# A change to a kernel

A Trainium2 kernel in raw Bass. Each change is traced through the code before it is run; then its result is given, and at the end why.

## The inputs

From the reference program:

~~~python
kernel_name = 'mk_adaln_d1_jaxref_r8_2682d9'
_drawn_inputs = setup_inputs
def setup_inputs(seed: int=0):
    np.random.seed(seed)
    _w = jnp.asarray
    def _L0_attn_setup():
        import jax, jax.numpy as jnp
        import numpy as np
        DIM_IN, DIM_K, DIM_V, NH = (128, 128, 128, 16)
        DK, DV = (DIM_K // NH, DIM_V // NH)
        key = jax.random.key(seed)
        kx, kq, kk, kv = jax.random.split(key, 4)
        x = jax.random.normal(kx, (4, 256, DIM_IN), dtype=jnp.float32)
        Wq = jax.random.normal(kq, (DIM_K, DIM_IN), dtype=jnp.float32) / np.sqrt(DIM_IN)
        Wk = jax.random.normal(kk, (DK, DIM_IN), dtype=jnp.float32) / np.sqrt(DIM_IN)
        Wv = jax.random.normal(kv, (DV, DIM_IN), dtype=jnp.float32) / np.sqrt(DIM_IN)
        return {'x': x, 'Wq': Wq, 'Wk': Wk, 'Wv': Wv}
    _L0_attn_in = _L0_attn_setup()
    def _L0_ffn_setup():
        import jax, jax.numpy as jnp
        import numpy as np
        TOP_K = 2
        key = jax.random.key(seed)
        ks = jax.random.split(key, 6)
        B, T, H, E, F = (2, 256, 128, 8, 512)
        s = 0.02
        return {'hidden_states': jax.random.normal(ks[0], (B, T, H), dtype=jnp.float32), 'router_w': jax.random.normal(ks[1], (E, H), dtype=jnp.float32) * s, 'w1': jax.random.normal(ks[2], (E, F, H), dtype=jnp.float32) * s, 'b1': jax.random.normal(ks[3], (E, F), dtype=jnp.float32) * s, 'w2': jax.random.normal(ks[4], (E, H, F), dtype=jnp.float32) * s, 'b2': jax.random.normal(ks[5], (E, H), dtype=jnp.float32) * s}
    _L0_ffn_in = _L0_ffn_setup()
    _L0_c = _w((lambda *s: np.random.randn(*s).astype(np.float32) * 0.05)(8, 128))
    _L0_wmod = _w((lambda *s: np.random.randn(*s).astype(np.float32) * 0.05)(128, 6 * 128) * 128 ** (-0.5))
    _d = {'L0_attn_x': _L0_attn_in['x'], 'L0_attn_Wq': _L0_attn_in['Wq'], 'L0_attn_Wk': _L0_attn_in['Wk'], 'L0_attn_Wv': _L0_attn_in['Wv'], 'L0_ffn_router_w': _L0_ffn_in['router_w'], 'L0_ffn_w1': _L0_ffn_in['w1'], 'L0_ffn_b1': _L0_ffn_in['b1'], 'L0_ffn_w2': _L0_ffn_in['w2'], 'L0_ffn_b2': _L0_ffn_in['b2'], 'L0_c': _L0_c, 'L0_wmod': _L0_wmod}
    _x0 = _d['L0_attn_x']
    _d['L0_attn_x'] = jax.random.normal(jax.random.fold_in(jax.random.key(seed), 1), (8, 512, 128), dtype=_x0.dtype)
    del _x0
    return _d
def setup_inputs(seed=0):
    import zlib
    import numpy as np
    out = dict(_drawn_inputs(seed))
    spreads = {}
    factors = {'L0_ffn_router_w': 6.366,
     'L0_ffn_w1': 6.052,
     'L0_ffn_b1': 8.0,
     'L0_ffn_w2': 5.951,
     'L0_ffn_b2': 8.0}
    for name, (base, spread) in spreads.items():
        noise = np.random.default_rng([zlib.crc32(name.encode()), seed]).standard_normal(out[name].shape)
        drawn = base * np.exp(spread * noise) if base else spread * noise
        out[name] = jnp.asarray(drawn.astype(out[name].dtype))
    for name, factor in factors.items():
        out[name] = (out[name] * factor).astype(out[name].dtype)
    return out
~~~

## The kernel

This version passes the check below. Parts that the changes do not touch are left out, as marked.

~~~python
import math
import concourse.bass as bass
# ... lines 3 to 9 stand in the diff
AX = mybir.AxisListType
B, S, D = 8, 512, 128
NH, DK = 16, 8
T = S // 128
NT = B * T
E, F = 8, 512
FC = F // 128
TS = 128
# ... lines 18 to 22 left out
CAP = B * S + TS
LISTS = 2 * E
ROW = D + 16
G = 4
NG = NH // G
SCALE = DK ** -0.5
EPS = 1e-5
# ... lines 30 to 44 stand in the diff
FROM_ZERO = "routed0 routed1 scattered0 scattered1 scattered2 scattered3 scattered4 scattered5 scattered6 scattered7 \
    scattered8 scattered9 scattered10 scattered11 scattered12 scattered13 scattered14 scattered15"
class Chain:
    def __init__(self, eng, sem, at=0, passed=None):
        self.eng, self.sem, self.at, self.passed = eng, sem, at, passed
    def link(self, ins):
        ins.then_inc(self.sem, 1)
        self.at = self.at + 1
# ... lines 53 to 66 stand in the diff
    out_rows = out.rearrange("b s d -> (b s) d")
    ctx = ExitStack()
    with ctx:
        def sb(name, shape, dt=FP32):
            return ctx.enter_context(nc.sbuf_tensor(name, shape, dt))
        semaphores = {name: ctx.enter_context(nc.semaphore(name)) for name in (SEMAPHORES + FROM_ZERO).split()}
        sem = semaphores.get
        X = sb("X", [128, NT, D])
        consts = sb("consts", [128, CONSTS])
        ident, before, ones = (consts[:, 128 * n:128 * (n + 1)] for n in range(3))
# ... lines 77 to 80 left out
        rw = sb("rw", [D, QUAD])
        wm = sb("wm", [D, 6 * D])
        W1 = sb("W1", [128, E, F + FC + D])
        W2 = sb("W2", [128, E, FC, D])
# ... lines 85 to 92 left out
        zero = sb("zero", [128, 1])
# ... lines 94 to 101 stand in the diff
        LOADED = 3 * 16
        c_loaded, loaded, experts_loaded = sem("c_loaded"), sem("loaded"), sem("experts_loaded")
        x_arrived = [sem(f"x_arrived{c}") for c in range(XC)]
        passed, dve_own, silu_exp, silu_done = sem("passed"), sem("dve_own"), sem("silu_exp"), sem("silu_done")
        mod_own, diag_done = sem("mod_own"), sem("diag_done")
# ... lines 107 to 126 stand in the diff
            mean, var, tmp = mean[:, tiles], var[:, tiles], ln_tmp[:, tiles]
            own.link(own.eng.tensor_tensor(tmp, even, odd, ALU.subtract))
# ... lines 129 to 165 left out
        diag = sb("diag", [D, B, 4, D])
        P = [sb(f"P{p}", [128, G, S]) for p in (0, 1)]
        EARLIER, MIDDLE, LATER = slice(0, NT // XC), slice(NT // XC, NT // 2), slice(NT // 2, NT)
        def carved(tensor, order, at, *shape):
            flat = tensor[:].rearrange(order)
            flat = flat if flat.dtype == FP32 else flat.bitcast(FP32)
            part = flat[:, at:at + math.prod(shape)]
            if len(shape) == 2:
                part = part.rearrange("p (a b) -> p a b", a=shape[0])
            if len(shape) == 3:
# ... lines 176 to 193 stand in the diff
        IN_TURN = (KEYS_VALUES, QUERIES)
        WIDE = (S, 128)
        ON_POOL, ON_VECTOR = (0, 1), (2, 3)
        VECTOR_FIRST = 4
        def by_vector(b):
            return range(T) if b < VECTOR_FIRST else ON_VECTOR
# ... lines 200 to 202 left out
            return 4 * (1 - b % 2)
# ... lines 204 to 224 stand in the diff
                eng.tensor_scalar(xn[b % 2][:, t, :], X[:, n, :], ln_mean[:, n:n + 1], ln_rstd[:, n:n + 1],
                                  ALU.subtract, ALU.mult).then_inc(done, 1)
        def prepare_sync(eng):
            rows = x.rearrange("b (t p) d -> p (b t) d", p=128)
# ... lines 229 to 252 stand in the diff
            own.link(eng.tensor_scalar(scales, scales, 1.0, None, ALU.add))
# ... lines 254 to 261 left out
            for b in range(VECTOR_FIRST, B):
                eng.wait_ge(var_done, known(b))
                eng.wait_ge(xT_done, START + b - 1)
                normalize(eng, b, xn_done, ON_POOL)
            eng.wait_ge(loaded, START + LOADED)
            eng.wait_ge(lo_done, START + 2 * B)
            for b in range(0, B, 2):
                shape = [D, 2, 4, D]
# ... lines 270 to 282 stand in the diff
                eng.wait_ge(xT_done, START + b + 1)
                eng.wait_ge(proj_done, START + b - 1)
                nc.scalar.activation(hT[b % 2], bank(front(b)), ACT.Identity, bias=mod_T[:, 0, b:b + 1],
                                     scale=mod_T[:, 1, b:b + 1]).then_inc(hT_done, 1)
            def hi(b):
# ... lines 288 to 311 stand in the diff
            eng.wait_ge(var1_done, START + 8)
# ... lines 313 to 319 stand in the diff
                    eng.wait_ge(var1_done, START + 16)
# ... lines 321 to 347 stand in the diff
            eng.memset(zero[:], 0.0).then_inc(const_set, 1)
            arrived_stats(eng, EARLIER)
            eng.wait_ge(silu_exp, START + 1)
            own.link(eng.tensor_scalar(silu_den[:], silu_den[:], 1.0, None, ALU.add))
            own.link(eng.reciprocal(silu_den[:], silu_den[:]))
            own.link(eng.tensor_tensor(siluT[:], silu_den[:], cT[:], ALU.mult))
# ... lines 354 to 365 stand in the diff
            normalize(eng, 0, first_xn, by_vector(0))
            normalize(eng, 1, first_xn, by_vector(1))
# ... lines 368 to 376 left out
        def prepare_tensor(eng):
            def turn_rows(b):
                eng.wait_ge(first_xn, START + sum(len(by_vector(n)) for n in range(b + 1)))
                if b >= VECTOR_FIRST:
                    eng.wait_ge(xn_done, START + (b + 1 - VECTOR_FIRST) * len(ON_POOL))
                eng.wait_ge(hT_done, START + b - 1)
                for t in range(T):
                    ins = eng.transpose(bank(front(b))[:, 128 * t:128 * (t + 1)], xn[b % 2][:, t, :], ident)
# ... lines 385 to 391 stand in the diff
                                     start=True, stop=True, tile_position=(0, QUAD * q))
                ins.then_inc(proj_done, 1)
            def turn_values(b):
                eng.wait_ge(kv_out, START + b + 1)
                eng.wait_ge(v_copied, START + b - 1)
                eng.transpose(bank(front(b) + 3)[:, 0:128], kv[b % 2], ident).then_inc(vt_done, 1)
            eng.wait_ge(c_loaded, START + 32)
            eng.wait_ge(silu_done, START + 1)
            for k in range(6):
                ins = eng.matmul(bank(7)[:, k * B:(k + 1) * B], wm[:, D * k:D * (k + 1)], siluT[:], start=True, stop=True)
# ... lines 402 to 415 left out
        less_mean, var2, root2, newton, rstd2, shift2 = (sb(n, [128, NT]) for n in ("less_mean", "var2", "root2", "newton", "rstd2", "shift2"))
        minus_half = sb("minus_half", [128, T])
# ... lines 418 to 425 stand in the diff
        gated = sb("gated", [128, T, D])
        xn2 = [carved(diag, in_diag, 512 * p, T, D) for p in (0, 1)]
        hT2 = carved(diag, in_diag, 1024, S)
# ... lines 429 to 441 left out
        four, two = sb("four", [128, 2, T, 4]), sb("two", [128, 2, T, 2])
# ... lines 443 to 457 left out
        fill_at = sb("fill_at", [1, E], I32)
        own_slot = sb("own_slot", [128, NTILES])
        XD, YD, HD, UD = 8, 16, 5, 3
# ... lines 461 to 476 stand in the diff
        X1_OPS, VAR_OPS, NEWTON_OPS, ROWS_OPS, GAP_OPS = 3, 8, 6, 3, 4
# ... lines 478 to 491 left out
        ring_full, ring_used, ring_copied, score_done, exp_done, pv_done, att_out = (
            sem(n) for n in ("ring_full", "ring_used", "ring_copied", "score_done", "exp_done", "pv_done", "att_out"))
        max_split, x1_own, var2_done, rstd2_own, xn2_done, rows_own, top_own, slot_own, meta_own, begun = (
            sem(n) for n in ("max_split", "x1_own", "var2_done", "rstd2_own", "xn2_done", "rows_own", "top_own", "slot_own",
                             "meta_own", "begun"))
        shift_loaded = [sem(f"shift_loaded{p}") for p in (0, 1)]
        regrouped = [sem(f"regrouped{p}") for p in (0, 1)]
        routed = [sem(f"routed{p}") for p in (0, 1)]
        spare_filled, filled = sem("spare_filled"), sem("filled")
# ... lines 501 to 506 left out
        recip_done, lower_set, gap_own = sem("recip_done"), sem("lower_set"), sem("gap_own")
        y_loaded = [sem(f"y_loaded{p}") for p in range(CD)]
        out_stored = [sem(f"out_stored{p}") for p in range(CD)]
        PIECES = CHUNK[1] * T
        tail_sum = sem("tail_sum")
        late_loaded = [sem(f"late_loaded{n}") for n in range(PIECES)]
# ... lines 513 to 520 stand in the diff
            b = (g - n) // NG - 1
            return b if (g - n) % NG == 0 and 0 <= b < B else None
# ... lines 523 to 556 left out
        DOWN_BANK = [6, 7]
        def ring_bank(*unit):
            return bank(LATE_BANK) if unit in LATE_UNITS else bank(4 + RING_AT[unit] % RING)
# ... lines 560 to 573 left out
        def add_attention(eng, b, parts=(0, 1, 2)):
# ... lines 575 to 585 left out
        def variance(eng, b, parts=(0, 1)):
# ... lines 587 to 611 left out
        def rows(eng, b, parts=(0, 1)):
# ... lines 613 to 633 left out
        def top_two(own, b, parts=(0, 1, 2, 3)):
# ... lines 635 to 660 left out
        def slots(own, b, parts=(0, 1, 2)):
# ... lines 662 to 758 left out
        def tiles_at(p, depth, end):
            return (end - p + depth - 1) // depth
# ... lines 761 to 771 left out
        def late_store(eng, k):
            b, t, p = late_place(2 * k)
            eng.wait_ge(tail_sum, START + CHUNK[0] - MIXED + k + 1)
            at = b * S + t * 128
# ... lines 776 to 783 left out
        with nc.Block() as block:
# ... lines 785 to 794 stand in the diff
                    if m == 0 and b >= 2:
                        wait_full(eng, "heads turned", b - 2)
                    for j in range(G):
                        at = (m * G + j) * DK
                        eng.dma_start(heads_T[b % 2][at:at + DK, :], att_u[g % 2][QUAD * j:QUAD * j + DK, :]).then_inc(regrouped[g % 2], 16)
                    eng.dma_start(sums_T[b % 2][m * G:(m + 1) * G, :], att_u[g % 2][DK:128:QUAD, :]).then_inc(regrouped[g % 2], 16)
                def fill(experts):
                    eng.wait_ge(meta_own, START + META_SPLIT + 1)
                    for e in experts:
                        at = eng.value_load(fill_at[0:1, e:e + 1], min_val=0, max_val=E * CAP - TS)
                        eng.dma_start(h_sorted[bass.ds(at, TS), :], fill_rows[TS * e:TS * (e + 1), :]).then_inc(filled, 16)
                def load_tile(t):
# ... lines 807 to 818 left out
                    at = eng.value_load(tile_row[0:1, t:t + 1], min_val=0, max_val=E * CAP + (E - 1) * TS)
# ... lines 820 to 828 left out
                def store(b):
# ... lines 830 to 832 left out
                        eng.wait_ge(tail_sum, START + b - MIXED + 1)
# ... lines 834 to 843 stand in the diff
                    b = g // NG + 1
# ... lines 845 to 851 stand in the diff
                        shift(g + 1)
# ... lines 853 to 859 stand in the diff
                    if t == XD - 2:
# ... lines 861 to 875 left out
                for p in range(CD):
                    eng.wait_ge(out_stored[p], START + sum(16 if b < CHUNK[0] else T // 2 * 16 for b in range(p, B, CD)))
            @block.tensor
            def _(eng):
                def maximum(g, s, j):
                    if g % NG == 0 and s == 0 and j == 0:
# ... lines 882 to 892 stand in the diff
                    return ins
                def turn_maxima(g):
                    wait_taken(eng, "maximum", g, T - 1, G - 1)
                    b = batch_at(g - 1, 1)
                    if b is not None:
                        for p in (0, 1):
                            eng.wait_ge(regrouped[p], START + (b + 1) * (NG // 2) * REGROUPS)
                    wait_free(eng, "maxima turned", g)
                    if b is not None:
                        sums_turned(eng, b, ring_bank("maxima turned", g)[:, 128:])
                    eng.transpose(ring_bank("maxima turned", g)[0:G * T, 0:128], neg_max[g % 2][:], ident).then_inc(ring_full, 1)
# ... lines 904 to 917 stand in the diff
                        eng.wait_ge(att_out, START + g)
                    eng.wait_ge(exp_done, START + (g * T + s) * 2 + 2)
                    for j in range(G):
                        ins = eng.matmul(bank(7)[QUAD * j:QUAD * (j + 1), :], V[buffer_of(g)][:, s, :], P[s % 2][:, j, :],
# ... lines 922 to 928 left out
                def turn_heads(b):
                    wait_free(eng, "heads turned", b)
                    for t in range(T):
                        ins = eng.transpose(ring_bank("heads turned", b)[:, 128 * t:128 * (t + 1)],
                                            heads_T[b % 2][:, 128 * t:128 * (t + 1)], ident)
# ... lines 934 to 940 stand in the diff
                    eng.wait_ge(diag_done, START + b // 2 + 1)
                    eng.matmul(bank(b % 4), ones, diag[:, b, :, :].rearrange("p k d -> p (k d)"), start=True, stop=True).then_inc(row_done, 1)
                def turn_batch(b):
                    eng.wait_ge(rows_own, START + (b + 1) * ROWS_OPS)
                    wait_free(eng, "rows turned", b)
                    for t in range(T):
                        ins = eng.transpose(ring_bank("rows turned", b)[:, 128 * t:128 * (t + 1)], hs[b % 2][:, t, 0:D], ident)
                    ins.then_inc(ring_full, 1)
                def logits(b):
                    wait_taken(eng, "rows turned", b)
                    wait_free(eng, "logits", b)
                    for t in range(T):
                        ins = eng.matmul(ring_bank("logits", b)[:, E * t:E * (t + 1)], hT2[:, 128 * t:128 * (t + 1)], rw[:, 0:E],
# ... lines 954 to 966 left out
                def up(t):
# ... lines 968 to 971 left out
                    for c in range(FC):
                        ins = eng.matmul(bank(t % UD)[:, TS * c:TS * (c + 1)], w1_now[t % HD][:, 128 * c:128 * (c + 1)], xsT[t % HD],
                                         start=True, stop=True)
                    ins.then_inc(up_done, 1)
                def down(t):
                    e = eng.value_load(tile_expert[0:1, t:t + 1], min_val=0, max_val=E - 1)
                    eng.wait_ge(gelu_done, START + (t + 1) * FC)
                    if t >= 2:
                        eng.wait_ge(y_out, START + t - 1)
                    for c in range(FC):
                        ins = eng.matmul(bank(DOWN_BANK[t % 2])[:, 0:D], hid[t % HD][:, c, :], W2[:, bass.ds(e, 1), c, :].rearrange("p a d -> p (a d)"),
# ... lines 983 to 990 stand in the diff
                        if b >= 0 and b % 3 == 0 and b // 3 < B:
                            modulation_row(b // 3)
                        maximum(g, n // G, n % G)
# ... lines 994 to 1000 stand in the diff
                            if g + 2 < GROUPS:
                                maximum(g + 2, s, j)
# ... lines 1003 to 1055 left out
            def _(eng):
# ... lines 1057 to 1075 left out
                def copy_sums(b, turned):
                    if b >= 2:
                        eng.wait_ge(recip_done, START + b - 1)
                    return nc.scalar.copy(sums[b % 2][:].rearrange("p t h -> p (t h)"), turned)
# ... lines 1080 to 1086 stand in the diff
                    nc.scalar.copy(neg_max_T[g % 2][:], ring_bank("maxima turned", g)[0:G * T, 0:128]).then_inc(ring_copied, 1)
                def sums_out(b):
                    wait_full(eng, "sums turned", b)
                    copy_sums(b, ring_bank("sums turned", b)[:, 0:T * NH]).then_inc(ring_copied, 1)
# ... lines 1091 to 1178 left out
                for n in range(PIECES):
                    b, t, p = late_place(n)
                    eng.wait_ge(late_loaded[n], START + 16)
                    nc.scalar.activation(first[p][:, t, :], y[p][:, t, 0, :], ACT.Copy,
                                         scale=weight[:, b * T + t, 0:1]).then_inc(first_done, 1)
                for k in range(T // 2, PIECES // 2):
# ... lines 1185 to 1193 stand in the diff
                        wait_taken(eng, "maxima turned", (b + 1) * NG + 2)
# ... lines 1195 to 1357 left out
                        late_weigh(2 * k + 3)
# ... lines 1359 to 1370 stand in the diff
                    eng.indirect_dma_start(y_rows, bass.IndirectOffsetOnAxis(ap=to_now[t % YD], axis=0),
# ... lines 1372 to 1424 left out
                        sum_rows(COMBINE_AT[t - 2])
# ... lines 1426 to 1440 stand in the diff
    constants = np.zeros((128, CONSTS), np.float32)
    constants[:, 0:128] = np.eye(128)
# ... lines 1443 to 1448 left out
    fill_rows = np.zeros((2 * E * TS, ROW), np.float32)
    fill_rows[:, D] = 2 * B * S - 1 + np.arange(2 * E * TS)
# ... lines 1451 to 1457 stand in the diff
        "b1_t": laid(np.asarray(L0_ffn_b1).reshape(E, FC, 128), 2, 0, 1),
        "w2_t": laid(np.asarray(L0_ffn_w2).reshape(E, D, FC, 128), 3, 0, 2, 1),
        "b2": laid(L0_ffn_b2),
# ... lines 1461 to 1467 stand in the diff
    args = [nc.dram_tensor(name, a.shape, mybir.dt.from_np(a.dtype), kind="ExternalInput").ap() for name, a in arrays.items()]
    out = nc.dram_tensor("out", (B, S, D), FP32, kind="ExternalOutput").ap()
# ... lines 1470 to 1472 left out
~~~

## The check

Each version is built for the chip and then run in the instruction-level simulator with its race detector on. The run must end, and the outputs must be finite and agree with the reference within bounds. A version can fail by a data race, a semaphore race, a deadlock, NaN or inf, wrong values, a read of memory that it has not written, or a refusal by the build. The simulator fills memory that was never written with NaN and refuses most reads of bytes that still belong to an earlier tile.

## Change 1, to the kernel above

~~~diff
--- before.py
+++ after.py
@@ -3,7 +3,7 @@
 from concourse import mybir
 from contextlib import ExitStack
 FP32 = mybir.dt.float32
-BF16 = mybir.dt.bfloat16
+F32R = mybir.dt.float32r
 I32 = mybir.dt.int32
 ALU = mybir.AluOpType
 ACT = mybir.ActivationFunctionType
@@ -30,15 +30,17 @@
 QUAD = 32
 CONSTS = 4 * 128 + E + NT + 1
 KEYS = slice(2 * DK, 3 * DK)
+HALF, PRODUCTS = 64, 4 * DK
+OPERANDS = PRODUCTS + 2
 START = 64
 SEMAPHORES = """
-    xn_done xT_done hT_done proj_done hi_done rest_done mid_done lo_done v_set v_copied ring_full ring_used ring_copied
+    xn_done xT_done hT_done proj_done hi_done lo_done v_set v_copied ring_full ring_used ring_copied
     score_done exp_done pv_done att_out xn2_done rows_own top_own slot_own meta_own begun to_set share_done
     w_copied xsT_done xsT_out up_done gelu_done down_done y_out weight_own x_arrived0 x_arrived1 x_arrived2 x_arrived3
-    batch_loaded0 batch_loaded1 stored0 stored1 stored2 stored3 stored4 stored5 shift_loaded0 shift_loaded1 regrouped0 regrouped1 spare_filled filled
+    batch_loaded0 batch_loaded1 stored0 stored1 stored2 stored3 stored4 stored5 stored6 stored7 shift_loaded0 shift_loaded1 regrouped0 regrouped1 spare_filled filled
     tile_loaded0 tile_loaded1 tile_loaded2 tile_loaded3 tile_loaded4 tile_loaded5 tile_loaded6 tile_loaded7
     y_loaded0 y_loaded1 y_loaded2 y_loaded3 out_stored0 out_stored1 out_stored2 out_stored3 c_loaded loaded experts_loaded passed
-    dve_own silu_exp silu_done mod_own diag_done mod_out col_done row_done row_out const_set op_set cleared rows_loaded
+    dve_own silu_exp silu_done mod_own diag_done mod_out col_done row_done row_out const_set op_set rows_loaded
     stat_own var_done var1_done std_done var2_done rstd2_own max_split x1_own first_done mix_own sum_done recip_done lower_set gap_own first_xn kv_out vt_done
     tail_sum late_loaded0 late_loaded1 late_loaded2 late_loaded3 late_loaded4 late_loaded5 late_loaded6 late_loaded7
 """
@@ -53,14 +55,14 @@
         self.eng.wait_ge(self.sem, START + self.at)
         if self.passed:
             self.eng.sem_inc(self.passed, 1)
-def split_in_three(own, whole, rest, part):
-    own.link(own.eng.tensor_copy(part[0], whole))
-    own.link(own.eng.tensor_tensor(rest, whole, part[0], ALU.subtract))
-    own.link(own.eng.tensor_copy(part[1], rest))
-    own.link(own.eng.tensor_tensor(part[2], rest, part[1], ALU.subtract))
-def adaln_block(nc, x, wq_t, wkv_t, router_t, w1_t, b1_t, w2_t, b2, c_t, wmod, constants, shift_rows, fill_rows, out):
-    q_parts = nc.dram_tensor("q_parts", (B, 3, DK, NH, S), BF16, kind="Internal").ap()
-    k_parts = nc.dram_tensor("k_parts", (B, 128, 3, 128), BF16, kind="Internal").ap()
+def rounded(a):
+    return a.bitcast(F32R)
+def split_in_two(own, whole, part):
+    own.link(own.eng.tensor_copy(rounded(part[0]), whole))
+    own.link(own.eng.tensor_tensor(rounded(part[1]), whole, part[0], ALU.subtract))
+def adaln_block(nc, x, wq_t, wkv_t, router_t, w1_t, b1_t, w2_t, b2, c_t, wmod, constants, fill_rows, out):
+    q_parts = nc.dram_tensor("q_parts", (B, 2, 2, DK, NH // 2, S), FP32, kind="Internal").ap()
+    k_parts = nc.dram_tensor("k_parts", (B, 128, 2, 128), FP32, kind="Internal").ap()
     v_cols = nc.dram_tensor("v_cols", (B, 128, T * QUAD), FP32, kind="Internal").ap()
     h_sorted = nc.dram_tensor("h_sorted", (E * CAP + E * TS, ROW), FP32, kind="Internal").ap()
     y_rows = nc.dram_tensor("y_rows", (2 * B * S + 2 * E * TS, D), FP32, kind="Internal").ap()
@@ -94,8 +96,8 @@
         ps = ctx.enter_context(nc.psum_tensor("ps", [128, 8 * 512], FP32))
         def bank(n, count=1):
             return ps[:, 512 * n:512 * (n + count)]
-        Q = [sb(f"Q{p}", [128, NH, S], BF16) for p in (0, 1)]
-        K = [sb(f"K{p}", [128, 2, S], BF16) for p in (0, 1)]
+        Q = [sb(f"Q{p}", [128, NH // 2, S]) for p in (0, 1)]
+        K = [sb(f"K{p}", [128, 2, S]) for p in (0, 1)]
         V = [sb(f"V{p}", [128, T, QUAD]) for p in (0, 1)]
         ln_stats = sb("ln_stats", [128, NT, 6])
         XC = 4
@@ -107,20 +109,23 @@
         mod_out = sem("mod_out")
         batch_loaded = [sem(f"batch_loaded{p}") for p in (0, 1)]
         col_done, row_done, row_out = sem("col_done"), sem("row_done"), sem("row_out")
-        const_set, op_set, cleared, rows_loaded = sem("const_set"), sem("op_set"), sem("cleared"), sem("rows_loaded")
+        const_set, op_set, rows_loaded = sem("const_set"), sem("op_set"), sem("rows_loaded")
         stat_own, var_done, var1_done, std_done = sem("stat_own"), sem("var_done"), sem("var1_done"), sem("std_done")
-        LOADS = 3 + 6 + 1
-        def load_operands(eng, b, p, loaded, begin=0, end=3):
-            for blk in range(begin, end):
-                rows = slice(QUAD * blk, QUAD * blk + 3 * DK)
-                eng.dma_start(Q[p][rows, :, :].rearrange("p h t -> p (h t)"),
-                              q_parts[b, blk].rearrange("d h t -> d (h t)")[:, None, :].to_broadcast([DK, 3, NH * S])
-                              ).then_inc(loaded[p], 16)
-                for n in (0, 1):
-                    eng.dma_start(K[p][rows, n, :].rearrange("p (q t) -> p q t", q=T),
-                                  k_parts[b].rearrange("(q c) i t -> c i q t", q=T)[KEYS].rearrange("c i q t -> (c i) q t")
+        LOADS, SET_ROWS = 4 + 8 + 1, 1 + 8 + 4
+        def shift_place(r):
+            return slice(HALF * r + PRODUCTS, HALF * r + OPERANDS)
+        def load_operands(eng, b, p, loaded, halves=(0, 1)):
+            for r in halves:
+                for i in (0, 1):
+                    at = HALF * r + 2 * DK * i
+                    eng.dma_start(Q[p][at:at + 2 * DK, :, :].rearrange("p h t -> p (h t)"),
+                                  q_parts[b, i, r].rearrange("d h t -> d (h t)")[:, None, :].to_broadcast([DK, 2, NH // 2 * S])
                                   ).then_inc(loaded[p], 16)
-            if begin == 0:
+                    for n in (0, 1):
+                        eng.dma_start(K[p][at:at + 2 * DK, n, :].rearrange("p (q t) -> p q t", q=T),
+                                      k_parts[b].rearrange("(q c) i t -> c i q t", q=T)[KEYS].rearrange("c i q t -> (c i) q t")
+                                      ).then_inc(loaded[p], 16)
+            if 0 in halves:
                 eng.dma_start(V[p][:].rearrange("p t c -> p (t c)"), v_cols[b]).then_inc(loaded[p], 16)
         def variances(own, tiles, mean, var):
             even, odd = ln_stats[:, tiles, 1], ln_stats[:, tiles, 4]
@@ -176,18 +181,22 @@
                 part = part.rearrange("p (a b c) -> p a b c", a=shape[0], b=shape[1])
             return part
         in_diag, in_parts, in_Q, in_P = "d b k e -> d (b k e)", "d s -> d s", "p h s -> p (h s)", "p h s -> p (h s)"
-        SETS, SET = 6, 3 * (S + 128)
-        all_parts = sb("parts", [D, SETS * SET], BF16)
-        q_part = [all_parts[:, SET * n:SET * n + 3 * S].rearrange("d (i s) -> d i s", i=3) for n in range(SETS)]
-        kv_part = [all_parts[:, SET * n + 3 * S:SET * (n + 1)].rearrange("d (i s) -> d i s", i=3) for n in range(SETS)]
-        vcol = [sb(f"vcol{n}", [128, T, QUAD]) for n in range(SETS)]
-        stored = [sem(f"stored{n}") for n in range(SETS)]
+        in_W1, in_W2 = "p e f -> p (e f)", "p e c d -> p (e c d)"
+        SETS, SET = 4, 2 * (S + 128)
+        HELD = F + FC + D + FC * TS + TS
+        all_parts = sb("parts", [D, max(SETS * SET, 4 * HELD)])
+        q_part = [carved(all_parts, in_parts, SET * n, 2, S) for n in range(SETS)]
+        q_part = q_part + [carved(W1, in_W1, SET * n, 2, S) for n in range(B - SETS)]
+        kv_part = [carved(all_parts, in_parts, SET * n + 2 * S, 2, 128) for n in range(SETS)]
+        kv_part = kv_part + [carved(W1, in_W1, SET * n + 2 * S, 2, 128) for n in range(B - SETS)]
+        vcol = [carved(W2, in_W2, T * QUAD * n, T, QUAD) for n in range(B)]
+        all_vcol = carved(W2, in_W2, 0, B * T, QUAD)
+        stored = [sem(f"stored{b}") for b in range(B)]
         STORES = 3 * 16
         xn = [carved(P[0], in_P, 512 * p, T, D) for p in (0, 1)]
         hT = [carved(P[0], in_P, 1024 + 512 * p, S) for p in (0, 1)]
-        rest = [carved(P[1], in_P, 1024 * p, 2, S) for p in (0, 1)]
-        xn_done, xT_done, hT_done, proj_done, hi_done, rest_done, mid_done, lo_done, v_set, v_copied = (
-            sem(n) for n in ("xn_done", "xT_done", "hT_done", "proj_done", "hi_done", "rest_done", "mid_done", "lo_done", "v_set", "v_copied"))
+        xn_done, xT_done, hT_done, proj_done, hi_done, lo_done, v_set, v_copied = (
+            sem(n) for n in ("xn_done", "xT_done", "hT_done", "proj_done", "hi_done", "lo_done", "v_set", "v_copied"))
         first_xn, kv_out, vt_done = sem("first_xn"), sem("kv_out"), sem("vt_done")
         kv = [carved(P[1], in_P, 1024 * p + 640, 128) for p in (0, 1)]
         QUERIES, KEYS_VALUES = 0, 1
@@ -204,21 +213,18 @@
         def projected(b, n):
             return bank(front(b) + 1 + n)[:, 0:WIDE[n]]
         def part(b, n, i):
-            return (q_part, kv_part)[n][b % SETS][:, i, :]
-        def rest_of(b, n):
-            return rest[b % 2][:, n, 0:WIDE[n]]
+            return (q_part, kv_part)[n][b][:, i, :]
         def arrived_stats(eng, tiles):
             for n in range(tiles.start, tiles.stop):
                 if n % (NT // XC) == 0:
                     eng.wait_ge(x_arrived[n * XC // NT], START + 16)
                 eng.bn_stats(ln_stats[:, n, :], X[:, n, :]).then_inc(stat_own, 1)
         def store(eng, b):
-            k = b % SETS
             eng.wait_ge(v_copied, START + b + 1)
-            eng.dma_start(v_cols[b], vcol[k][:].rearrange("p t c -> p (t c)")).then_inc(stored[k], 16)
+            eng.dma_start(v_cols[b], vcol[b].rearrange("p t c -> p (t c)")).then_inc(stored[b], 16)
             eng.wait_ge(lo_done, START + (b + 1) * 2)
-            eng.dma_start(q_parts[b].rearrange("i d h t -> (d h) i t"), q_part[k]).then_inc(stored[k], 16)
-            eng.dma_start(k_parts[b], kv_part[k]).then_inc(stored[k], 16)
+            eng.dma_start(q_parts[b].rearrange("i r d h t -> (r d h) i t"), q_part[b]).then_inc(stored[b], 16)
+            eng.dma_start(k_parts[b], kv_part[b]).then_inc(stored[b], 16)
         def normalize(eng, b, done, tokens):
             for t in tokens:
                 n = b * T + t
@@ -229,24 +235,27 @@
             for c in range(XC // 2, XC):
                 these = slice(c * NT // XC, (c + 1) * NT // XC)
                 eng.dma_start(X[:, these, :], rows[:, these, :]).then_inc(x_arrived[c], 16)
-            eng.wait_ge(op_set, START + 3)
+            eng.wait_ge(op_set, START + 1)
             eng.dma_start(rw[:, 0:E], router_t).then_inc(rows_loaded, 16)
-            for p in (0, 1):
-                for blk in range(3):
-                    eng.dma_start(K[p][QUAD * blk + 24:QUAD * blk + 32, 1, :], shift_rows).then_inc(rows_loaded, 16)
             store(eng, 0)
-            eng.wait_ge(cleared, START + 4)
             eng.wait_ge(stored[0], START + STORES)
             load_operands(eng, 0, 0, batch_loaded)
             for b in range(1, B):
                 store(eng, b)
+            for b in range(B):
+                eng.wait_ge(stored[b], START + STORES)
             eng.dma_start(W1[:, :, 0:F], w1_t).then_inc(experts_loaded, 16)
             eng.dma_start(W1[:, :, F:F + FC], b1_t).then_inc(experts_loaded, 16)
             eng.dma_start(W2[:], w2_t).then_inc(experts_loaded, 16)
             eng.dma_start(W1[:, :, F + FC:], b2.partition_broadcast(128)).then_inc(experts_loaded, 16)
         def prepare_gpsimd(eng):
-            for operand in (rw, K[0], K[1]):
-                eng.memset(operand[:].bitcast(I32), 0).then_inc(op_set, 1)
+            own = Chain(eng, op_set)
+            own.link(eng.memset(rw[:].bitcast(I32), 0))
+            for p in (0, 1):
+                for r in (0, 1):
+                    for n in (0, 1):
+                        own.link(eng.memset(K[p][shift_place(r), n, :], float(n)))
+                    own.link(eng.memset(Q[p][shift_place(r), :, :], 0.0))
             eng.wait_ge(mod_out, START + 1)
             own = Chain(eng, mod_own)
             scales, gates = mod_T[:, 1:5:3, :], mod_T[:, 2:6:3, :]
@@ -270,13 +279,7 @@
                 eng.tensor_tensor(diag[:, b:b + 2, :, :], ident[:, None, None, :].to_broadcast(shape),
                                   mod_T[:, 2:6, b:b + 2, None].rearrange("p k b o -> p b k o").to_broadcast(shape),
                                   ALU.mult).then_inc(diag_done, 1)
-        def quarters_of(operand, quarters):
-            words = operand[:].bitcast(FP32).rearrange("p h t -> p (h t)")
-            return [words[:, n * NH * S // 8:(n + 1) * NH * S // 8] for n in quarters]
         def prepare_scalar(eng):
-            def clear(p, quarters):
-                for part in quarters_of(Q[p], quarters):
-                    nc.scalar.activation(part, zero[:].to_broadcast(list(part.shape)), ACT.Copy).then_inc(cleared, 1)
             def deviations(tiles):
                 nc.scalar.activation(ln_rstd[:, tiles], ln_rstd[:, tiles], ACT.Sqrt, bias=eps[:]).then_inc(std_done, 1)
             def modulate(b):
@@ -288,24 +291,16 @@
                 eng.wait_ge(proj_done, START + b + 1)
                 eng.wait_ge(vt_done, START + b - 1)
                 nc.scalar.copy(kv[b % 2], projected(b, KEYS_VALUES)).then_inc(kv_out, 1)
-                eng.wait_ge(stored[b % SETS], START + b // SETS * STORES)
                 for n in IN_TURN:
-                    nc.scalar.copy(part(b, n, 0), projected(b, n)).then_inc(hi_done, 1)
-            def mid(b):
-                for order, n in enumerate(IN_TURN):
-                    eng.wait_ge(rest_done, START + b * 2 + order + 1)
-                    nc.scalar.copy(part(b, n, 1), rest_of(b, n)).then_inc(mid_done, 1)
+                    nc.scalar.copy(rounded(part(b, n, 0)), projected(b, n)).then_inc(hi_done, 1)
             eng.wait_ge(c_loaded, START + 32)
             eng.wait_ge(const_set, START + 2)
             nc.scalar.activation(silu_den[:], cT[:], ACT.Exp, bias=zero[:], scale=-1.0).then_inc(silu_exp, 1)
             nc.scalar.preload_act_table(ACT.Sqrt)
-            clear(0, (0,))
             eng.wait_ge(var_done, START + 7)
             deviations(EARLIER)
-            clear(0, (1,))
             eng.wait_ge(col_done, START + 1)
             nc.scalar.copy(mod_T[:], bank(7)[:, 0:6 * B].rearrange("p (k b) -> p k b", k=6)).then_inc(mod_out, 1)
-            clear(0, (2, 3))
             eng.wait_ge(mod_own, START + 1)
             modulate(0)
             modulate(1)
@@ -313,7 +308,6 @@
             deviations(MIDDLE)
             hi(0)
             for b in range(B):
-                mid(b)
                 if b + 2 < B:
                     modulate(b + 2)
                 if b == 0:
@@ -321,27 +315,17 @@
                     deviations(LATER)
                 if b + 1 < B:
                     hi(b + 1)
-            clear(1, range(4))
         def prepare_vector(eng):
             def take(b):
-                k = b % SETS
-                if b != 1 and b + 2 < B:
+                if b + 2 < B:
                     eng.wait_ge(var_done, known(b + 2))
                     eng.wait_ge(xT_done, START + b + 1)
                     normalize(eng, b + 2, first_xn, by_vector(b + 2))
-                eng.wait_ge(lo_done, START + (b - 1) * 2)
                 for order, n in enumerate(IN_TURN):
                     eng.wait_ge(hi_done, START + b * 2 + order + 1)
-                    eng.tensor_tensor(rest_of(b, n), projected(b, n), part(b, n, 0), ALU.subtract).then_inc(rest_done, 1)
-                if b == 0:
-                    eng.wait_ge(xT_done, START + 2)
-                    normalize(eng, 3, first_xn, by_vector(3))
-                eng.wait_ge(stored[k], START + b // SETS * STORES)
-                for order, n in enumerate(IN_TURN):
-                    eng.wait_ge(mid_done, START + b * 2 + order + 1)
-                    eng.tensor_tensor(part(b, n, 2), rest_of(b, n), part(b, n, 1), ALU.subtract).then_inc(lo_done, 1)
+                    eng.tensor_tensor(rounded(part(b, n, 1)), projected(b, n), part(b, n, 0), ALU.subtract).then_inc(lo_done, 1)
                 eng.wait_ge(vt_done, START + b + 1)
-                eng.tensor_copy(vcol[k][:, :, 0:DK],
+                eng.tensor_copy(vcol[b][:, :, 0:DK],
                                 bank(front(b) + 3)[:, 0:T * QUAD].rearrange("p (t c) -> p t c", t=T)[:, :, 0:DK]).then_inc(v_copied, 1)
             own = Chain(eng, dve_own)
             eng.memset(eps[:], EPS).then_inc(const_set, 1)
@@ -354,12 +338,10 @@
             eng.sem_inc(silu_done, 1)
             eng.wait_ge(stat_own, START + EARLIER.stop)
             variances(Chain(eng, var_done), EARLIER, ln_mean, ln_rstd)
-            for n in range(SETS):
-                eng.memset(vcol[n][:], 0.0).then_inc(v_set, 1)
-            eng.wait_ge(v_set, START + SETS)
-            for n in range(SETS):
-                eng.memset(vcol[n][:, :, DK:DK + 1], 1.0).then_inc(v_set, 1)
-            eng.wait_ge(v_set, START + 2 * SETS)
+            eng.memset(all_vcol, 0.0).then_inc(v_set, 1)
+            eng.wait_ge(v_set, START + 1)
+            eng.memset(all_vcol[:, :, DK:DK + 1], 1.0).then_inc(v_set, 1)
+            eng.wait_ge(v_set, START + 2)
             eng.wait_ge(std_done, START + 1)
             eng.reciprocal(ln_rstd[:, EARLIER], ln_rstd[:, EARLIER]).then_inc(var_done, 1)
             eng.wait_ge(var_done, known(0))
@@ -385,7 +367,7 @@
                 ins.then_inc(xT_done, 1)
             def project(b):
                 eng.wait_ge(hT_done, START + b + 1)
-                eng.wait_ge(rest_done, START + (b - 1) * 2)
+                eng.wait_ge(lo_done, START + (b - 1) * 2)
                 eng.matmul(projected(b, QUERIES), wq[:], hT[b % 2], start=True, stop=True)
                 for q in range(T):
                     ins = eng.matmul(projected(b, KEYS_VALUES)[QUAD * q:QUAD * (q + 1), :], wkv[:], hT[b % 2][:, 128 * q:128 * (q + 1)],
@@ -418,8 +400,7 @@
         att = [sb(f"att{p}", [128, T, D]) for p in (0, 1)]
         neg_max = [sb(f"neg_max{p}", [128, G * T]) for p in (0, 1)]
         neg_max_T = [sb(f"neg_max_T{p}", [G * T, 128]) for p in (0, 1)]
-        max_rest = [sb(f"max_rest{p}", [G * T, 128]) for p in (0, 1)]
-        max_parts = [sb(f"max_parts{p}", [G * T, 3, 128], BF16) for p in (0, 1)]
+        max_parts = [sb(f"max_parts{p}", [G * T, 2, 128]) for p in (0, 1)]
         att_u = [sb(f"att_u{p}", [128, S]) for p in (0, 1)]
         recip = [sb(f"recip{p}", [128, T, NH]) for p in (0, 1)]
         sums_T = [sb(f"sums_T{p}", [NH, S]) for p in (0, 1)]
@@ -461,16 +442,16 @@
         xs = [sb(f"xs{p}", [128, ROW]) for p in range(XD)]
         to_now_all = sb("to_now", [128, YD], I32)
         to_now = [to_now_all[:, p:p + 1] for p in range(YD)]
-        fifth, HELD = NT * E, F + FC + D + FC * TS + TS
+        fifth = NT * E
         w1_now = [carved(all_parts, in_parts, HELD * p, F + FC + D) for p in range(HD - 1)] + [carved(P[1], in_P, fifth, F + FC + D)]
         hid = [carved(all_parts, in_parts, HELD * p + 644, FC, TS) for p in range(HD - 1)] + [carved(P[1], in_P, fifth + 644, FC, TS)]
         xsT = [carved(all_parts, in_parts, HELD * p + 1156, TS) for p in range(HD - 1)] + [carved(P[1], in_P, fifth + 1156, TS)]
         ys = [carved(P[0], in_P, D * p, D) for p in range(YD)]
         masked = carved(P[1], in_P, 0, NT, E)
         CD = 4
-        y = [carved(Q[p // 2], in_Q, 2048 * (p % 2), T, 2, D) for p in range(CD)]
-        first = [carved(Q[p // 2], in_Q, 2048 * (p % 2) + 1024, T, D) for p in range(CD)]
-        res = [carved(Q[p // 2], in_Q, 2048 * (p % 2) + 1536, T, D) for p in range(CD)]
+        y = [carved(Q[p // 2], in_Q, 1024 * (p % 2), T, 2, D) for p in range(CD)]
+        first = [carved(diag, in_diag, 512 * p, T, D) for p in range(CD)]
+        res = [carved(diag, in_diag, 512 * (CD + p), T, D) for p in range(CD)]
         RING = 3
         REGROUPS = (G + 1) * 16
         GROUPS = B * NG
@@ -513,8 +494,10 @@
         LAST = B - 1
         def buffer_of(g):
             return g // NG % 2
-        def heads_of(g):
-            return slice(g % NG * G, g % NG * G + G)
+        def pairs_of(g):
+            return slice(g % NG * G // 2, (g % NG + 1) * G // 2)
+        def operand(tensor, r):
+            return rounded(tensor[HALF * r:HALF * r + OPERANDS, :, :])
         def tokens_of(b):
             return slice(b * T, (b + 1) * T)
         def batch_at(g, n):
@@ -785,10 +768,14 @@
             @block.sync
             def _(eng):
                 def shift(g):
-                    eng.wait_ge(max_split, START + (g + 1) * 4)
-                    for blk in range(3):
-                        at = QUAD * blk + 24
-                        eng.dma_start(Q[buffer_of(g)][at:at + 1, heads_of(g), :], max_parts[g % 2][:, blk, :]).then_inc(shift_loaded[g % 2], 16)
+                    if g == 0:
+                        eng.wait_ge(op_set, START + SET_ROWS)
+                    eng.wait_ge(max_split, START + (g + 1) * 2)
+                    for r in (0, 1):
+                        for part in (0, 1):
+                            at = HALF * r + PRODUCTS + part
+                            eng.dma_start(Q[buffer_of(g)][at:at + 1, pairs_of(g), :], max_parts[g % 2][8 * r:8 * r + 8, part, :]
+                                          ).then_inc(shift_loaded[g % 2], 16)
                 def regroup(g):
                     b, m = g // NG, g % NG
                     eng.wait_ge(att_out, START + g + 1)
@@ -834,10 +821,7 @@
                     eng.dma_start(out_rows[b * S:(b + 1) * S, :].rearrange("(t p) d -> p t d", p=128), res[b % CD]).then_inc(out_stored[b % CD], 16)
                 prepare_sync(eng)
                 shift(0)
-                for k in range(SETS):
-                    eng.wait_ge(stored[k], START + tiles_at(k, SETS, B) * STORES)
-                eng.wait_ge(cleared, START + 8)
-                load_operands(eng, 1, 1, batch_loaded, 0, 3)
+                load_operands(eng, 1, 1, batch_loaded)
                 eng.wait_ge(row_out, START + B)
                 eng.dma_start(h_sorted[E * CAP:, :], fill_rows[E * TS:, :]).then_inc(spare_filled, 16)
                 for g in range(GROUPS):
@@ -845,7 +829,7 @@
                     refill = g % NG == 0 and 2 <= b < B
                     if refill:
                         eng.wait_ge(pv_done, START + g * T)
-                        load_operands(eng, b, b % 2, batch_loaded, 0, 1)
+                        load_operands(eng, b, b % 2, batch_loaded, (0,))
                     if 0 < g < GROUPS - 2:
                         regroup(g - 1)
                     if g + 1 < GROUPS:
@@ -853,7 +837,7 @@
                     if g == GROUPS - 2:
                         regroup(g - 1)
                     if refill:
-                        load_operands(eng, b, b % 2, batch_loaded, 1, 3)
+                        load_operands(eng, b, b % 2, batch_loaded, (1,))
                 regroup(GROUPS - 2)
                 for t in range(NTILES):
                     load_tile(t)
@@ -882,11 +866,9 @@
                         eng.wait_ge(batch_loaded[buffer_of(g)], START + (g // NG // 2 + 1) * (16 * LOADS))
                     unit = ("maximum", g, s, j)
                     wait_free(eng, *unit)
-                    for q in range(128 // QUAD):
-                        at = 128 * s + QUAD * q
-                        ins = eng.matmul(ring_bank(*unit)[QUAD * q:QUAD * (q + 1), :], Q[buffer_of(g)][:, g % NG * G + j, at:at + QUAD],
-                                         K[buffer_of(g)][:, 0, :], start=True, stop=True, tile_position=(0, QUAD * q))
-                    ins.then_inc(ring_full, 1)
+                    p, r = buffer_of(g), j % 2
+                    eng.matmul(ring_bank(*unit), operand(Q[p], r)[:, g % NG * 2 + j // 2, 128 * s:128 * (s + 1)], operand(K[p], r)[:, 0, :],
+                               start=True, stop=True, tile_position=(HALF * r, 0)).then_inc(ring_full, 1)
                 def sums_turned(eng, b, to):
                     for t in range(T):
                         ins = eng.transpose(to[:, NH * t:NH * (t + 1)], sums_T[b % 2][:, 128 * t:128 * (t + 1)], ident[0:NH, 0:NH])
@@ -904,14 +886,12 @@
                 def scores(g, s, u):
                     p = buffer_of(g)
                     if s == 0 and u == 0:
-                        eng.wait_ge(shift_loaded[g % 2], START + (g // 2 + 1) * 48)
+                        eng.wait_ge(shift_loaded[g % 2], START + (g // 2 + 1) * 64)
                     if g > 0 or s > 0:
                         eng.wait_ge(exp_done, START + (g * T + s) * 2 + u - 1)
-                    for j in range(2):
-                        for q in range(128 // QUAD):
-                            at = 128 * s + QUAD * q
-                            ins = eng.matmul(bank(2 * u + j)[QUAD * q:QUAD * (q + 1), :], K[p][:, 1, at:at + QUAD],
-                                             Q[p][:, g % NG * G + 2 * u + j, :], start=True, stop=True, tile_position=(0, QUAD * q))
+                    for r in (1, 0):
+                        ins = eng.matmul(bank(2 * u + r), operand(K[p], r)[:, 1, 128 * s:128 * (s + 1)], operand(Q[p], r)[:, g % NG * 2 + u, :],
+                                         start=True, stop=True, tile_position=(HALF * r, 0))
                     ins.then_inc(score_done, 1)
                 def values(g, s):
                     if s == 0 and g > 0:
@@ -934,7 +914,7 @@
                     ins.then_inc(ring_full, 1)
                 def modulation_row(b):
                     if b == 0:
-                        eng.wait_ge(rest_done, START + B * 2)
+                        eng.wait_ge(lo_done, START + B * 2)
                         eng.wait_ge(v_copied, START + B)
                     if b >= 4:
                         eng.wait_ge(row_out, START + b - 3)
@@ -983,8 +963,9 @@
                                          start=(c == 0), stop=(c == FC - 1))
                     ins.then_inc(down_done, 1)
                 prepare_tensor(eng)
-                eng.wait_ge(rest_done, START + (B - 1) * 2)
+                eng.wait_ge(lo_done, START + (B - 1) * 2)
                 eng.wait_ge(v_copied, START + B - 1)
+                eng.wait_ge(op_set, START + SET_ROWS)
                 for g in (0, 1):
                     for n in range(G * T):
                         b = g * (G * T) + n - 5
@@ -994,7 +975,7 @@
                     if g == 0:
                         turn_maxima(0)
                 eng.wait_ge(row_out, START + B)
-                eng.wait_ge(rows_loaded, START + 7 * 16)
+                eng.wait_ge(rows_loaded, START + 16)
                 for g in range(GROUPS):
                     for s in range(T):
                         for j in range(G):
@@ -1080,7 +1061,7 @@
                 def maxima_out(g):
                     wait_full(eng, "maxima turned", g)
                     if g >= 2:
-                        eng.wait_ge(max_split, START + (g - 1) * 4)
+                        eng.wait_ge(max_split, START + (g - 1) * 2)
                     b = batch_at(g - 1, 1)
                     if b is not None:
                         copy_sums(b, ring_bank("maxima turned", g)[:, 128:128 + T * NH])
@@ -1185,9 +1166,11 @@
                     late_store(eng, k)
             @block.vector
             def _(eng):
+                def max_column(s, j):
+                    return (j % 2) * (G // 2 * T) + j // 2 * T + s
                 def take_maximum(g, s, j):
                     wait_full(eng, "maximum", g, s, j)
-                    eng.tensor_reduce(neg_max[g % 2][:, j * T + s:j * T + s + 1], ring_bank("maximum", g, s, j), AX.X, ALU.max,
+                    eng.tensor_reduce(neg_max[g % 2][:, max_column(s, j):max_column(s, j) + 1], ring_bank("maximum", g, s, j), AX.X, ALU.max,
                                       negate=True).then_inc(ring_used, 1)
                 def take_sums(b):
                     if b < LAST:
@@ -1359,12 +1342,12 @@
             @block.gpsimd
             def _(eng):
                 def split(g):
-                    own = Chain(eng, max_split, g * 4, passed)
+                    own = Chain(eng, max_split, g * 2, passed)
                     wait_taken(eng, "maxima turned", g)
                     if g >= 2:
-                        eng.wait_ge(shift_loaded[g % 2], START + g // 2 * 48)
+                        eng.wait_ge(shift_loaded[g % 2], START + g // 2 * 64)
                     eng.sem_inc(passed, 1)
-                    split_in_three(own, neg_max_T[g % 2][:], max_rest[g % 2][:], [max_parts[g % 2][:, part, :] for part in range(3)])
+                    split_in_two(own, neg_max_T[g % 2][:], [max_parts[g % 2][:, part, :] for part in range(2)])
                 def scatter(t):
                     eng.wait_ge(to_set, START + t + 1)
                     eng.wait_ge(y_out, START + t + 1)
@@ -1426,15 +1409,12 @@
                 assert max(COMBINE_AT) + 2 < NTILES
 def kernel(L0_attn_x, L0_attn_Wq, L0_attn_Wk, L0_attn_Wv, L0_ffn_router_w, L0_ffn_w1, L0_ffn_b1, L0_ffn_w2, L0_ffn_b2,
            L0_c, L0_wmod):
-    import ml_dtypes
     import numpy as np
     from concourse import bacc
     from concourse.bass_utils import run_bass_kernel_spmd
     def laid(a, *axes):
         a = np.asarray(a)
         return np.ascontiguousarray(a.transpose(axes) if axes else a)
-    shift_rows = np.zeros((DK, S), ml_dtypes.bfloat16)
-    shift_rows[0] = 1
     wkv_t = np.zeros((D, QUAD), np.float32)
     wkv_t[:, 0:DK] = np.asarray(L0_attn_Wv).T
     wkv_t[:, KEYS] = np.asarray(L0_attn_Wk).T
@@ -1451,7 +1431,7 @@
     fill_rows[:, D + 1] = -1
     arrays = {
         "x": laid(L0_attn_x),
-        "wq_t": laid(np.asarray(L0_attn_Wq).reshape(NH, DK, D), 2, 1, 0).reshape(D, D),
+        "wq_t": laid(np.asarray(L0_attn_Wq).reshape(NH // 2, 2, DK, D), 3, 1, 2, 0).reshape(D, D),
         "wkv_t": wkv_t,
         "router_t": laid(L0_ffn_router_w, 1, 0),
         "w1_t": laid(L0_ffn_w1, 2, 0, 1),
@@ -1461,7 +1441,6 @@
         "c_t": laid(L0_c, 1, 0),
         "wmod": laid(L0_wmod),
         "constants": constants,
-        "shift_rows": shift_rows,
         "fill_rows": fill_rows,
     }
     nc = bacc.Bacc("TRN2", target_bir_lowering=False, num_devices=1)
~~~

### Trace

1. Hunks in order.
   - F32R replaces BF16, with HALF=64, PRODUCTS=32, OPERANDS=34.
   - Semaphores rest_done, mid_done and cleared go; stored6 and stored7 arrive.
   - The split has two parts. q_parts is (B,2,2,8,8,512), k_parts (B,128,2,128).
   - Q is [128,8,512] and K [128,2,512], both fp32. LOADS=13, SET_ROWS=13.
   - q_part, kv_part and vcol get one set per batch, in all_parts, W1 and W2.
   - store, prepare_sync, the gpsimd memsets, hi, take, vcol memsets and project waits change.
   - max_parts is [16,2,128]; max_rest goes.
   - `y` stays in Q at a 1024 stride; `first` and `res` move to diag.
   - shift issues 4 DMAs. Matmuls use row tiles 0 and 64. Counts 48→64 and 4→2. max_column and the wq_t order are new.

2. Space. Q stays at 16384 bytes per buffer. K grows 2048→4096 for each of two, +4096. all_parts goes from 6·1920·2=23040 to 5136·4=20544, −2496. vcol gives back 3072 and max_rest 1024; max_parts adds 512. The net is −1984 bytes, so no new pressure.

3. Head layout: does row r·64+d·8+h meet the right head? `reshape(NH // 2, 2, DK, D), 3, 1, 2, 0` gives columns (r,d,h), head 2h+r. The store writes `(r d h) i t`, strides that merge. The load puts q_parts[b,i,r] on partitions 64r+16i+2d+k, with k the broadcast of 2. K lands as `(c i)`, partition 2c+i. So for Q part i, both K parts meet dimension d, giving all four products in rows 0..31. For group g, head j uses pair g%4·2+j//2 and r=j%2, which is head g%4·4+j. The layout agrees.

4. Shift rows. `max_column` gives (j%2)·8+(j//2)·4+s. j=0,s=0 is 0; j=1,s=3 is 11; j=3,s=3 is 15. After the transpose, rows 8r..8r+7 hold two pairs by four token tiles of 128: 1024 values. The destination `Q[...][at:at+1, pairs_of(g), :]` is 1×2×512, same order. at is 32, 33, 96, 97. K there is float(n): 0 for n=0 (maximum), 1 for n=1 (scores), so both parts of −max are added only in scores.

5. Is every row of `operand(...)` written first? Rows 0..31 and 64..95 come from loads; 32..33 and 96..97 from memsets. Rows 34..63, once cleared, are no longer read. For finiteness, 0·Q needs a finite Q row, and the 0.0 memset gives it. Memsets start at partitions 32 and 96. Count: rw 1, then per (p,r) two K and one Q, 1+4·3=13=SET_ROWS. TensorE waits `op_set, START + SET_ROWS` before the maxima, and shift(0) waits the same before its DMA overwrites the memset Q rows. Sync's wait at START+1 is met only by the rw memset, because Chain waits after each link.

6. Load counts. Q 2·2=4, K 2·2·2=8, V 1: 13·16=208 per batch, matching LOADS. Shift: four DMAs, 64 per group; g=0 waits 64, g=2 waits 128 on semaphore 0, g=31 waits 16·64 on semaphore 1. split(2) waits 64. max_split is 2 per group: shift(g) waits 2(g+1); maxima_out(2) waits 2, split(0) finished. The bases agree.

7. Refill. At g=(b−1)·4, `pv_done, START + g * T` covers all groups of batch b−2, so its scores are over before Q and K are replaced. Loads do not touch the shift rows. shift(g) of the new batch waits for that batch's split, which follows its maxima; those waited for batch_loaded.

8. Parts in W1 and W2. Four sets of 1280 words are 5120, W1 has 8·644=5152. Eight vcol of 128 words fit W2's 4096. `all_vcol` takes (32,32) through the two-dimension branch. Do expert loads overwrite parts still being read? Sync waits every `stored[b]` at 48 before the first W1 or W2 DMA. Those need only lo_done and v_copied, produced in the preparation, before shift(0); no cycle appears. w1_now in all_parts needs 4·1284=5136, the allocation, and copies from W1 follow experts_loaded.

9. Removed waits. hi no longer waits on stored, and each batch has its own set. project(b) waits `lo_done, START + (b - 1) * 2`: take(b−2) has read banks that project(b) overwrites, and that read followed hi. take(0) normalises batch 2 after xT_done 1; take(1) normalises batch 3 after xT_done 2, before its subtraction. Neither needs its own lo_done. Scalar's modulate(2) needs xT_done 3, hence normalize(2), which take(0) does before it needs anything from modulate(2). Lines 402–415 hold TensorE's order and are not shown; lo_done now stands where rest_done stood, one subtraction after hi. modulation_row(0) waits lo_done 16. No cycle is found.

10. PSUM and tiles. maximum writes one 512-column bank; M=128, K=34, row tile 64r, column 0. Two row tiles in one bank at once would collide, as the Trainium skill's PSUM page warns. Scores use `bank(2 * u + r)`, so a bank always sees the same r, and the two tiles run in different banks. A ring bank is reused only after wait_free for the reader. float32r forces the full col_grp, and here all 128 columns are used, so it matches.

11. Engine legality. ScalarE copies PSUM to SBUF. VectorE's subtraction has one PSUM input. GpSimd's split stays in SBUF. DMAs move fp32 to fp32, no cast on sync.

12. float32r operands: must producers be rounded? hi, lo and both max parts are written through `rounded`; DMAs carry those bits. The memsets of shift rows write plain fp32 0.0 and 1.0. Both are exact in any shorter mantissa, so the values are right; a builder that demanded a float32r writer could object. `first`, a ScalarE write, leaves Q, so only DMA and memset write Q unrounded. The Trainium skill does not say whether such a check exists.

13. Accuracy. Two rounded parts with all four products leave an error near fp32's own. The same hi and lo feed maximum and scores, so exp stays bounded.

14. `first` and `res` in diag fill words 0..4095, exactly B·4·D=4096. xn2 holds 0..1023 and hT2 1024..1535. Batch rows come back only after all batches are routed, so those two are dead. Lines 429–441 may carve more from diag, and they are not shown. y at 0 and 1024 of each Q is written after attention.

15. Weighing: counts, layouts, bounds and orders agree. The riskiest new access is the float32r read of shift rows set by memset, closed for order and content by `eng.wait_ge(op_set, START + SET_ROWS)`. The remaining doubts are a builder rule on rounding and an unseen tenant of diag. The forecast is a pass.

Verdict before the run: it passes the check (chance of passing: 72 in 100).

### Result

The version passed the check. It also gave the right result on a Trainium2 chip.

## Why change 1 passed

A near version failed with a data race:

~~~text
RaceCondition: Serialization hazard (Pool instruction with Q7 core 2 writing SBUF partitions 32-47 then Pool instruction with Q7 core 0 writing SBUF partitions 32-47): the earlier instruction is Pool instruction #5 and engine Pool is only synchronized with Pool instructions through #4 when the current instruction issues; two Q7 cores both reading, or both writing, the same 16 SBUF partitions at the same time can corrupt data and hang the Pool engine (seen on trn2 hardware). Make the Pool engine wait for the earlier instruction's completion before it issues the current one.
Earlier instruction:
[cut]
~~~

From that version to this one:

~~~diff
--- before.py
+++ after.py
@@ -250,10 +250,11 @@
             eng.dma_start(W1[:, :, F + FC:], b2.partition_broadcast(128)).then_inc(experts_loaded, 16)
         def prepare_gpsimd(eng):
-            eng.memset(rw[:].bitcast(I32), 0).then_inc(op_set, 1)
+            own = Chain(eng, op_set)
+            own.link(eng.memset(rw[:].bitcast(I32), 0))
             for p in (0, 1):
                 for r in (0, 1):
                     for n in (0, 1):
-                        eng.memset(K[p][shift_place(r), n, :], float(n)).then_inc(op_set, 1)
-                    eng.memset(Q[p][shift_place(r), :, :], 0.0).then_inc(op_set, 1)
+                        own.link(eng.memset(K[p][shift_place(r), n, :], float(n)))
+                    own.link(eng.memset(Q[p][shift_place(r), :, :], 0.0))
             eng.wait_ge(mod_out, START + 1)
             own = Chain(eng, mod_own)
~~~

The riskiest spot is the run of memsets in `prepare_gpsimd`. `rw` starts at partition 0, so Q7 core 2 writes its partitions 32-47. `shift_place(0)` starts at 64·0+32=32, so core 0 writes partitions 32-33 of `K[0]`. `shift_place(1)` starts at 96, which core 6 has in the `rw` memset.

The message states the rule: two Q7 cores may not both write the same 16 partitions at once. The GPSIMD page adds that consecutive Pool instructions are no barrier between the cores.

`own = Chain(eng, op_set)` keeps this right: each `own.link` increments `op_set`, then runs `self.eng.wait_ge(self.sem, START + self.at)` before the next memset issues.

The near version had only `.then_inc(op_set, 1)`. Its message names core 2, then core 0, on partitions 32-47, with Pool not synchronized with the earlier instruction; the pair is likely the `rw` memset and the first `K[0]` memset.

The earlier passing kernel issued `for operand in (rw, K[0], K[1])` unchained, but all three start at partition 0, so each core stayed on its own partitions.

The trace in hindsight. The forecast was right. Steps 3 to 7 carried the verdict: the head layout, 13 loads, 13 `op_set` increments and 64 shift increments per group recount correctly.

Step 5 quotes the deciding device, "Chain waits after each link", but only for Sync's wait. The trace never tested one Pool memset against the next, although step 5 gives the starts 32 and 96 and counts the `rw` memset, whose start at partition 0 it leaves out, and step 15 named another access as riskiest.

The result settles step 12's doubt about rounding: the build accepts memset shift rows. It also leaves no fault seen from an unseen tenant of `diag` in step 14. Steps 8, 9, 10 and 14 lean partly on left-out lines.

To carry over. When a change adds GpSimd memsets at a new start partition, work out which Q7 core serves each partition in them and in the Pool instructions before and after, and look for a completion wait or an explicit drain between any two that have different cores both reading, or both writing, the same 16 partitions.
